# A change to a kernel

A Trainium2 kernel in raw Bass. Each change is traced through the code before it is run; then its result is given, and at the end why.

## The inputs

The reference program's inputs, by name, type and shape:

~~~text
L0_attn_x: float32 [4, 2048, 256]
L0_attn_norm_w: float32 [256]
L0_attn_norm_b: float32 [256]
L0_attn_in_proj_w: float32 [1024, 256]
L0_attn_conv_w_f: float32 [512, 1, 4]
L0_attn_conv_b_f: float32 [512]
L0_attn_x_proj_w_f: float32 [48, 512]
L0_attn_dt_proj_w_f: float32 [512, 16]
L0_attn_dt_proj_b_f: float32 [512]
L0_attn_A_log_f: float32 [512, 16]
L0_attn_D_f: float32 [512]
L0_attn_conv_w_r: float32 [512, 1, 4]
L0_attn_conv_b_r: float32 [512]
L0_attn_x_proj_w_r: float32 [48, 512]
L0_attn_dt_proj_w_r: float32 [512, 16]
L0_attn_dt_proj_b_r: float32 [512]
L0_attn_A_log_r: float32 [512, 16]
L0_attn_D_r: float32 [512]
L0_attn_out_proj_w: float32 [256, 512]
L0_ffn_attn_norm_w: float32 [256]
L0_ffn_ffn_norm_w: float32 [256]
L0_ffn_wq: float32 [256, 256]
L0_ffn_wk: float32 [64, 256]
L0_ffn_wv: float32 [64, 256]
L0_ffn_wo: float32 [256, 256]
L0_ffn_gate_w: float32 [8, 256]
L0_ffn_expert_w: float32 [8, 256, 256]
~~~

## The kernel

This version passes the check below. Parts that the changes do not touch are left out, as marked.

~~~python
import concourse.bass as bass
from concourse import mybir
from contextlib import ExitStack
F32 = mybir.dt.float32
BF16 = mybir.dt.bfloat16
ALU = mybir.AluOpType
ACT = mybir.ActivationFunctionType
AX = mybir.AxisListType
P = 128
C = 256
CK = C // P
CH = 512
TT = CH // P
HEADS, KVH, HD = 16, 4, 16
REP = HEADS // KVH
KW = KVH * HD
NE = 8
DI, DS, DTR = 512, 16, 16
# ... lines 19 to 23 left out
class Phase:
# ... lines 25 to 28 left out
    def sb(self, name, shape, dtype=F32):
        return self.ctx.enter_context(self.nc.sbuf_tensor(f"{self.tag}_{name}", shape, dtype))
    def sem(self, name):
        self.sems.append(self.nc.alloc_semaphore(f"{self.tag}_{name}"))
# ... lines 33 to 44 left out
def hold(eng, sem, value, passed):
    eng.wait_ge(sem, value)
    eng.sem_inc(passed, 1)
# ... lines 48 to 51 left out
def make_constants(nc, ident):
    with Phase(nc, "const") as ph:
        made = ph.sem("made")
        with nc.Block() as block:
            @block.gpsimd
            def _(pool):
                nc.gpsimd.memset(ident[:, :], 0.0).then_inc(made, 1)
                pool.wait_ge(made, 1)
                nc.gpsimd.affine_select(out=ident[:, :], in_=ident[:, :], compare_op=ALU.not_equal, fill=1.0,
                                        base=0, pattern=[[-1, P]], channel_multiplier=1).then_inc(made, 1)
                pool.wait_ge(made, 2)
def ffn_in(nc, tag, psum, ident, x, t_out, qp, kp, v_out, w_norm, wqT, wkT, wvT, B, S):
    NC = S // CH
    n_chunks = B * NC
    STORES = 16 * (TT + 3 * (CK + 1))
    with Phase(nc, tag) as ph:
        sb, sem = ph.sb, ph.sem
# ... lines 69 to 93 left out
        with nc.Block() as block:
            @block.sync
            def _(sp):
# ... lines 97 to 101 left out
                def chunk(i, last):
# ... lines 103 to 113 left out
                    for part, done in enumerate((high, mid, low)):
                        sp.wait_ge(done, 2 * (i + 1))
                        for m in range(CK):
                            heads = bass.ds(b * HEADS + m * (P // HD), P // HD)
                            sp.dma_start(qp[heads, part, :, token], q3[:, part, m, :]).then_inc(stored, 16)
# ... lines 119 to 123 left out
            def _(dve):
                def norm(i):
# ... lines 126 to 128 left out
                    hold(dve, stats, 2 * TT * i + TT, dve_passed)
# ... lines 130 to 143 left out
                    for t in range(TT):
                        nc.vector.tensor_scalar(tn[:, t, :], xs[:, t, :], mv[:, t, 0:1], rs[:, 0, t:t + 1],
                                                ALU.subtract, ALU.mult).then_inc(t_ready, 1)
# ... lines 147 to 151 left out
                def split(i):
                    dve.wait_ge(q_ps, i + 1)
                    dve.wait_ge(high, 2 * i + 1)
                    nc.vector.tensor_tensor(qr[:, :, :], psum[:, 2:4, :], q3[:, 0, :, :], ALU.subtract).then_inc(rest, 1)
                    dve.wait_ge(high, 2 * i + 2)
                    nc.vector.tensor_tensor(kr[:, :], psum[0:KW, 4, :], k3[:, 0, :], ALU.subtract).then_inc(rest, 1)
                    dve.wait_ge(stored, STORES * i)
                    dve.wait_ge(mid, 2 * i + 1)
                    nc.vector.tensor_tensor(q3[:, 2, :, :], qr[:, :, :], q3[:, 1, :, :], ALU.subtract).then_inc(low, 1)
                    dve.wait_ge(mid, 2 * i + 2)
                    nc.vector.tensor_tensor(k3[:, 2, :], kr[:, :], k3[:, 1, :], ALU.subtract).then_inc(low, 1)
                norm(0)
                def chunk(i, last):
                    if not last:
                        norm(i + 1)
                    split(i)
                looped(dve, n_chunks, chunk)
            @block.tensor
            def _(pe):
                pe.wait_ge(w_in, 64)
                def chunk(i, last):
                    pe.wait_ge(aT_sb, CK * i)
                    for t in range(TT):
                        pe.wait_ge(a_ready, TT * i + t + 1)
                        for k in range(CK):
                            ins = nc.tensor.transpose(psum[:, k, t * P:(t + 1) * P], an[:, t, k * P:(k + 1) * P],
                                                      ident[:, :])
                    ins.then_inc(aT_ps, 1)
# ... lines 180 to 182 left out
                    for m in range(CK):
                        for k in range(CK):
                            ins = nc.tensor.matmul(psum[:, 2 + m, :], wq[:, k, m * P:(m + 1) * P], aT[:, k, :],
                                                   start=k == 0, stop=k == CK - 1)
                    ins.then_inc(q_ps, 1)
                    for k in range(CK):
                        ins = nc.tensor.matmul(psum[0:KW, 4, :], wk[:, k, :], aT[:, k, :],
                                               start=k == 0, stop=k == CK - 1)
                    ins.then_inc(k_ps, 1)
                    for t in range(TT):
                        for k in range(CK):
                            ins = nc.tensor.matmul(psum[:, 5, t * KW:(t + 1) * KW], aT[:, k, t * P:(t + 1) * P],
                                                   wv[:, k, :], start=k == 0, stop=k == CK - 1)
                    ins.then_inc(v_ps, 1)
                looped(pe, n_chunks, chunk)
            @block.scalar
            def _(act):
# ... lines 200 to 204 left out
                def chunk(i, last):
                    act.wait_ge(aT_ps, i + 1)
                    act.wait_ge(v_ps, i)
                    for k in range(CK):
                        nc.scalar.activation(aT[:, k, :], psum[:, k, :], ACT.Copy, scale=wn[:, k:k + 1]).then_inc(aT_sb, 1)
# ... lines 210 to 213 left out
                    nc.scalar.activation(q3[:, 0, :, :], psum[:, 2:4, :], ACT.Copy).then_inc(high, 1)
                    act.wait_ge(k_ps, i + 1)
                    nc.scalar.activation(k3[:, 0, :], psum[0:KW, 4, :], ACT.Copy).then_inc(high, 1)
                    act.wait_ge(v_ps, i + 1)
                    nc.scalar.activation(vs[:, :, :], psum[:, 5, 0:TT * KW].rearrange("p (t n) -> p t n", n=KW),
                                         ACT.Copy).then_inc(v_ready, 1)
                    act.wait_ge(rest, 2 * i + 1)
                    nc.scalar.activation(q3[:, 1, :, :], qr[:, :, :], ACT.Copy).then_inc(mid, 1)
                    act.wait_ge(rest, 2 * i + 2)
                    nc.scalar.activation(k3[:, 1, :], kr[:, :], ACT.Copy).then_inc(mid, 1)
                root(0)
                looped(act, n_chunks, chunk)
PARTS = 6 * HD
SROWS = PARTS + 3
VW = 32
NEG = -3.0e38
def attention(nc, tag, psum, ident, qp, kp, v_in, ao, B, S):
# ... lines 231 to 237 stand in the diff
    NB = len(blocks)
    pieces = []
    for i in range(NT_Q):
        for c in range(0, i + 1, TT):
            w = min(TT, i + 1 - c) * P
            per = CH // w
            pieces += [(i, c, w, range(h, h + per)) for h in range(0, REP, per)]
    NP = len(pieces)
    PB = 4
    LAG = 2
    E0, PV0 = 1, PB - 1
    def diag(s):
        qb, kb = blocks[s]
# ... lines 251 to 295 stand in the diff
        K = [sb(f"k{p}", [SROWS, S], BF16) for p in range(NBUF)]
        V = [sb(f"v{p}", [P, S // P, VW]) for p in range(NBUF)]
        E = sb("e", [P, PB, REP, CH])
        O = sb("o", [P, CH])
        on = sb("on", [P, TT, REP, HD])
# ... lines 301 to 310 stand in the diff
        sp_passed, pool_passed, pe_passed = sem("sp_passed"), sem("pool_passed"), sem("pe_passed")
        s_ps, e_ready, masked, pv = sem("s_ps"), sem("e_ready"), sem("masked"), sem("pv")
        o_sb, oT_ps, recip, normed, stored = sem("o_sb"), sem("oT_ps"), sem("recip"), sem("normed"), sem("stored")
        BANK_O = 4
        LOADS = 160
        N_MADE = 3 * NBUF + 2
        def phase_steps(eng, step):
            step(0, 0, True)
            with eng.Fori(0, (N - 1) // NBUF) as j:
                for r in range(1, NBUF + 1):
                    step(j * NBUF + r, r % NBUF, False)
        with nc.Block() as block:
            @block.sync
            def _(sp):
                def load(it, par):
                    q, k, v = Q[par], K[par], V[par]
                    row = 0
                    for n in (3, 2, 1):
                        src = qp[bass.ds(it * REP, REP), 0:n, :, :]
                        sp.dma_start(q[row:row + n * HD, :, :], src.rearrange("h p d t -> (p d) h t")).then_inc(loaded[par], 16)
                        for r in range(n):
                            sp.dma_start(k[row + r * HD:row + (r + 1) * HD, :],
                                         kp[bass.ds(it, 1), 3 - n, :, :].rearrange("o d t -> (o d) t")).then_inc(loaded[par], 16)
# ... lines 334 to 343 stand in the diff
                    sp.dma_start(ao[bass.ds(b * S + qb * CH, CH), bass.ds(g * REP * HD, REP * HD)]
                                 .rearrange("(t p) c -> p t c", p=P),
                                 on[:, :, :, :].rearrange("p t h d -> p t (h d)")).then_inc(stored, 16)
# ... lines 347 to 365 stand in the diff
            def _(pool):
                pool.wait_ge(made, N_MADE)
                nc.gpsimd.affine_select(out=mask[:, :], in_=mask[:, :], compare_op=ALU.is_ge, fill=NEG, base=0,
                                        pattern=[[-1, P]], channel_multiplier=1).then_inc(made, 1)
                def step(it, par, first):
                    for s in range(NB):
                        if diag(s) >= 0:
                            off = diag(s) * P
                            hold(pool, e_ready, E0 + 2 * (it * NB + s + 1), pool_passed)
                            part = E[:, s % PB, :, off:off + P]
                            nc.gpsimd.affine_select(out=part, in_=part, compare_op=ALU.is_ge, fill=0.0, base=0,
                                                    pattern=[[0, REP], [1, P]], channel_multiplier=-1).then_inc(masked, 1)
                phase_steps(pool, step)
            @block.tensor
# ... lines 380 to 421 stand in the diff
                    pe.wait_ge(e_ready, E0 + 2 * (it * NB + s + 1))
                    if diag(s) >= 0:
                        n_diag = sum(diag(z) >= 0 for z in range(s + 1))
                        pe.wait_ge(masked, it * NQB * TT + n_diag)
                    if kb == 0:
                        pe.wait_ge(o_sb, it * NQB + qb)
                    for h in range(REP):
                        ins = nc.tensor.matmul(psum[32 * h:32 * h + VW, BANK_O, off:CH], V[par][:, kb, :],
# ... lines 430 to 453 stand in the diff
                            ins = nc.tensor.matmul(psum[:, h, off:CH], k[:, kb * P:(kb + 1) * P],
# ... lines 455 to 502 stand in the diff
                        for hp in range(2):
                            act.wait_ge(s_ps, 2 * (it * NB + s) + hp + 1)
                            if hp == 0:
                                act.wait_ge(pv, PV0 + it * NB + s - PB + 1)
                            nc.scalar.activation(E[:, s % PB, 2 * hp:2 * hp + 2, off:CH], psum[:, 2 * hp:2 * hp + 2, off:CH],
                                                 ACT.Exp, scale=HD ** -0.5).then_inc(e_ready, 1)
                        if s >= LAG and closes(s - LAG):
# ... lines 510 to 519 stand in the diff
                    act.wait_ge(oT_ps, it * NQB + qb)
                    nc.scalar.activation(O[:, :], psum[:, BANK_O, :], ACT.Copy).then_inc(o_sb, 1)
                phase_steps(act, step)
                output(N - 1, NB - 1)
            @block.vector
            def _(dve):
                for p in range(NBUF):
                    nc.vector.memset(V[p][:, :, HD:VW], 0.0).then_inc(made, 1)
                    nc.vector.memset(K[p][PARTS:SROWS, :], 1.0).then_inc(made, 1)
                dve.wait_ge(made, 2 * NBUF)
                for p in range(NBUF):
# ... lines 531 to 558 stand in the diff
                    dve.wait_ge(stored, 16 * (it * NQB + qb))
                    nc.vector.tensor_tensor(on[:, :, :, :], o[:, :, :, 0:HD],
# ... lines 561 to 584 stand in the diff
    ADDED0 = 6
    with Phase(nc, tag) as ph:
        sb, sem = ph.sb, ph.sem
        aos = sb("aos", [P, TT, C])
        ts = sb("ts", [P, TT, C])
        xs = [sb(f"xs{p}", [P, TT, C]) for p in range(2)]
        h = [sb(f"h{p}", [P, TT, C]) for p in range(2)]
        un = sb("un", [P, TT, C])
        aT = sb("aT", [P, CK, CH])
        uT = [sb(f"uT{p}", [P, CK, CH]) for p in range(2)]
# ... lines 595 to 616 left out
        BANK_A, BANK_O, BANK_L, BANKS_E = 0, 2, 2, (4, 5, 6, 7)
# ... lines 618 to 624 left out
        with nc.Block() as block:
            @block.sync
            def _(sp):
                def load(i, par, first=False):
                    if not first:
                        hold(sp, aT_ps, i, sp_passed)
                        hold(sp, h_ready, 2 * i, sp_passed)
                    sp.dma_start(aos[:, :, :], rows(ao, i)).then_inc(at_in, 16)
                    sp.dma_start(ts[:, :, :], rows(t_in, i)).then_inc(at_in, 16)
                    if not first:
# ... lines 635 to 642 left out
                def step(i, par, nxt):
                    if nxt:
# ... lines 645 to 650 left out
            def _(pool):
# ... lines 652 to 657 left out
            def _(pe):
                pe.wait_ge(w_in, 80)
                def project(i):
                    pe.wait_ge(at_in, 32 * (i + 1))
                    pe.wait_ge(uT_sb, CK * i)
                    for t in range(TT):
                        for k in range(CK):
                            ins = nc.tensor.transpose(psum[:, BANK_A + k, t * P:(t + 1) * P],
                                                      aos[:, t, k * P:(k + 1) * P], ident[:, :])
                    ins.then_inc(aT_ps, 1)
                    pe.wait_ge(aT_sb, CK * (i + 1))
                    pe.wait_ge(l_sb, i)
                    for t in range(TT):
                        o = psum[:, BANK_O + t // 2, (t % 2) * C:(t % 2 + 1) * C]
                        for k in range(CK):
                            ins = nc.tensor.matmul(o, aT[:, k, t * P:(t + 1) * P], wo[:, k, :],
                                                   start=k == 0, stop=k == CK - 1)
                        if t % 2:
                            ins.then_inc(o_ps, 1)
                def gate(i, par):
                    for t in range(TT):
                        pe.wait_ge(u_ready, TT * i + t + 1)
                        for k in range(CK):
                            ins = nc.tensor.transpose(psum[:, BANK_A + k, t * P:(t + 1) * P],
                                                      un[:, t, k * P:(k + 1) * P], ident[:, :])
                    ins.then_inc(uT_ps, 1)
                    pe.wait_ge(uT_sb, CK * (i + 1))
                    for t in range(TT):
                        for k in range(CK):
                            ins = nc.tensor.matmul(psum[:, BANK_L, t * NE:(t + 1) * NE], uT[par][:, k, t * P:(t + 1) * P],
                                                   wg[:, k, :], start=k == 0, stop=k == CK - 1)
                    ins.then_inc(l_ps, 1)
                def experts(i, par, tiles):
                    for t in tiles:
                        for e in range(NP):
                            n = t * NP + e
                            pe.wait_ge(added, ADDED0 + TT * NE * i + 2 * (n - 3))
                            for k in range(CK):
                                ins = nc.tensor.matmul(psum[:, BANKS_E[n % 4], :], uT[par][:, k, t * P:(t + 1) * P],
                                                       we[:, k, 2 * e:2 * e + 2, :], start=k == 0, stop=k == CK - 1)
                            ins.then_inc(e_ps, 1)
                project(0)
                gate(0, 0)
                def step(i, par, nxt):
                    if nxt:
                        project(i + 1)
                    experts(i, par, range(0, TT - 1))
                    if nxt:
# ... lines 706 to 709 left out
            def _(act):
                act.wait_ge(w_in, 80)
                def first(i, par):
                    act.wait_ge(aT_ps, i + 1)
                    act.wait_ge(o_ps, 2 * i)
                    for k in range(CK):
                        nc.scalar.activation(aT[:, k, :], psum[:, BANK_A + k, :], ACT.Copy).then_inc(aT_sb, 1)
# ... lines 717 to 726 left out
                    if not (isinstance(i, int) and i < 2):
                        act.wait_ge(e_ps, TT * NP * (i - 1))
                    for k in range(CK):
                        nc.scalar.activation(uT[par][:, k, :], psum[:, BANK_A + k, :], ACT.Copy, scale=wn[:, k:k + 1]).then_inc(uT_sb, 1)
# ... lines 731 to 733 left out
                first(0, 0)
                def step(i, par, nxt):
                    if nxt:
                        first(i + 1, 1 - par)
                phase_steps(act, step)
            @block.vector
            def _(dve):
# ... lines 741 to 743 left out
                def normalise(i, par):
                    for n in range(2):
                        dve.wait_ge(o_ps, 2 * i + n + 1)
                        dve.wait_ge(at_in, 32 * (i + 1))
                        nc.vector.tensor_tensor(h[par][:, 2 * n:2 * n + 2, :],
                                                psum[:, BANK_O + n, :].rearrange("p (t c) -> p t c", t=2),
                                                ts[:, 2 * n:2 * n + 2, :], ALU.add).then_inc(h_ready, 1)
                    dve.wait_ge(squares, TT * (i + 1))
                    nc.vector.tensor_scalar(va[:, :], ss[:, :], 1.0 / C, 1e-6, ALU.mult, ALU.add).then_inc(small, 1)
                    dve.wait_ge(small, i + 1)
                    nc.vector.reciprocal(ri[:, :], va[:, :]).then_inc(inv_var, 1)
                    dve.wait_ge(roots, i + 1)
                    dve.wait_ge(uT_ps, i)
                    for t in range(TT):
                        nc.vector.tensor_scalar(un[:, t, :], h[par][:, t, :], rs[:, t:t + 1], None, ALU.mult).then_inc(u_ready, 1)
                def choose(i, par):
                    done = [0]
                    def did(ins):
                        ins.then_inc(gated, 1)
# ... lines 763 to 770 left out
                    did(nc.vector.reduce_max(best[:, :], lg[:, :, :], AX.X))
                    did(nc.vector.tensor_copy(sel[:, :, :], best[:, :].unsqueeze(2).to_broadcast([P, TT, NE])))
                    did(nc.vector.tensor_tensor(dl[:, :, :], lg[:, :, :], sel[:, :, :], ALU.subtract))
# ... lines 774 to 817 left out
def mamba_in(nc, tag, psum, ident, x, base, xp, zs, w_norm, b_norm, inT, B, S):
    NC = S // CH
    n_chunks = B * NC
    with Phase(nc, tag) as ph:
        sb, sem = ph.sb, ph.sem
# ... lines 823 to 840 left out
        with nc.Block() as block:
            @block.sync
            def _(sp):
# ... lines 844 to 867 left out
            def _(dve):
# ... lines 869 to 907 left out
            def _(pe):
                pe.wait_ge(w_in, 48)
                def chunk(i, last):
                    pe.wait_ge(aT_sb, CK * i)
                    for t in range(TT):
                        pe.wait_ge(a_ready, TT * i + t + 1)
                        for k in range(CK):
                            ins = nc.tensor.transpose(psum[:, k, t * P:(t + 1) * P], an[:, t, k * P:(k + 1) * P],
# ... lines 916 to 918 left out
                    for m in range(DM):
                        for half, bank, read, made in ((0, 2, x_ready, x_ps), (1, 4, z_ready, z_ps)):
                            if not (isinstance(i, int) and i == 0 and m < 2):
                                pe.wait_ge(read, DM * i + m - 1)
                            at = half * DI + m * P
                            for k in range(CK):
                                ins = nc.tensor.matmul(psum[:, bank + m % 2, :], wi[:, k, at:at + P], aT[:, k, :],
# ... lines 926 to 934 left out
            def _(act):
# ... lines 936 to 954 left out
def mamba_scan(nc, tag, psum, ident, reverse, xp, zs, y_other, y_out, conv_w, conv_b, xprojT, dtT, dt_b, a_log, d_w, B, S):
    NC = S // CH
    N = B * NC
    BC = 2 * DS
# ... lines 959 to 961 left out
    BANK_A = 4
# ... lines 963 to 971 left out
        sb, sem = ph.sb, ph.sem
# ... lines 973 to 1021 left out
                def store(i):
                    hold(sp, y_ready, DM * (i + 1), sp_passed)
                    sp.dma_start(cols(y_out, place(i)), yo[:, :, :]).then_inc(stored, 16)
# ... lines 1025 to 1162 left out
                    def split(at):
                        act.wait_ge(xp_ps, i + 1)
                        act.wait_ge(bc_rest, i)
                        nc.scalar.activation(xd[:, :], psum[0:BC + DTR, at, :], ACT.Copy).then_inc(xd_sb, 1)
                        act.wait_ge(xd_sb, i + 1)
                        nc.scalar.activation(bc[par][0:BC, :], xd[0:BC, :], ACT.Copy).then_inc(bc_high, 1)
# ... lines 1169 to 1254 left out
                    def split():
                        dve.wait_ge(bc_high, i + 1)
                        nc.vector.tensor_tensor(rest[:, :], xd[0:BC, :], bc[par][0:BC, :], ALU.subtract).then_inc(bc_rest, 1)
                        dve.wait_ge(bc_rest, i + 1)
                        nc.vector.tensor_copy(mid0[:, :], rest[:, :]).then_inc(made, 1)
# ... lines 1260 to 1326 left out
        sb, sem = ph.sb, ph.sem
# ... lines 1328 to 1331 left out
        w_in, loaded = sem("w_in"), [sem("loaded_even"), sem("loaded_odd")]
# ... lines 1333 to 1378 left out
def macaron_block(nc, x, out, f, m, B, S):
    NT, N = B * S, B * S // CH
# ... lines 1381 to 1391 left out
        psum = ctx.enter_context(nc.psum_tensor("psum", [P, 8, CH], F32))
        ident = ctx.enter_context(nc.sbuf_tensor("ident", [P, P], F32))
# ... lines 1394 to 1405 left out
def kernel(**inputs):
# ... lines 1407 to 1410 left out
    B, S, _ = a["L0_attn_x"].shape
    turned = lambda w: np.ascontiguousarray(np.swapaxes(w, -1, -2))
# ... lines 1413 to 1437 left out
~~~

## The check

Each version is built for the chip and then run in the instruction-level simulator with its race detector on. The run must end, and the outputs must be finite and agree with the reference within bounds. A version can fail by a data race, a semaphore race, a deadlock, NaN or inf, wrong values, a read of memory that it has not written, or a refusal by the build. The simulator fills memory that was never written with NaN and refuses most reads of bytes that still belong to an earlier tile. The race detector takes semaphore waits and drains, with what follows from them, as order. Queue order serves between TensorE's matmuls and transposes, except in the row-tile case below; on another engine it does not order a compute instruction's write after an earlier compute instruction's read, whatever the distance. It also counts as data races, when nothing orders them, two engines on one PSUM bank and 32-partition quadrant, reads included; two matmuls from different row tiles of one tiling mode into one bank and quadrant; and two Pool instructions in which different Q7 cores both read or both write the same 16 partitions, the cores being counted from each operand's start partition. A wait on an engine's compute instruction covers its earlier compute instructions. Most reads of SBUF or PSUM bytes last written under another tensor's name are refused, padding included.

## Change 1, to the kernel above

~~~diff
--- before.py
+++ after.py
@@ -231,7 +231,6 @@
     NT_Q = S // P
     NQB = S // CH
     N = B * KVH
-    MROWS = REP * NT_Q
     NBUF = 3
     assert N > 1 and (N - 1) % NBUF == 0
     blocks = [(qb, kb) for qb in range(NQB) for kb in range(TT * (qb + 1))]
@@ -251,45 +250,72 @@
         return kb - TT * qb
     def closes(s):
         return s >= 0 and blocks[s][1] == TT * (blocks[s][0] + 1) - 1
-    M_END = NB - 5 if NB >= 10 else 1
-    M_TURN = M_END
-    M_MID = M_TURN + 1
-    span = [CH - max(diag(s), 0) * P + 64 for s in range(NB)]
-    cost = [w * len(heads) + 90 for _, _, w, heads in pieces]
-    before = [0]
-    for s in range(NB):
-        due = sum(cost) * sum(span[:s + 1]) / sum(span[:M_END])
-        n = before[-1]
-        while n < NP and sum(cost[:n + 1]) <= due + 1:
-            n += 1
-        before.append(n)
-    assert before[M_END] == NP
-    share = [pieces[before[s]:before[s + 1]] for s in range(NB)]
-    uses = []
-    for s in range(NB):
-        uses += [("piece", n) for n in range(before[s], before[s + 1])]
+    HALF = NT_Q // 2
+    MR = REP * HALF
+    NP0 = sum(i < HALF for i, _, _, _ in pieces)
+    s_half = next(s for s in range(NB) if blocks[s][0] == NQB // 2)
+    D = max(1, s_half - 4)
+    width = [CH - max(diag(s), 0) * P for s in range(NB)]
+    def back_close(s):
         back = s - LAG - 1
         if back >= 0 and closes(back):
-            uses += [("out", blocks[back][0])]
-        elif back < 0 and closes(NB + back):
-            uses += [("out", NQB - 1)]
-        uses += [("max", 0)] * (s == M_TURN)
-    uses += [("gap", 0)] * (-len(uses) % 3)
-    place = {use: n for n, use in enumerate(uses)}
-    turn_bank = lambda use: 5 + place[use] % 3
+            return blocks[back][0]
+        if back < 0 and closes(NB + back):
+            return NQB - 1
+        return None
+    def spread(todo, steps, beside):
+        work = [w * len(heads) + 64 for _, _, w, heads in (pieces[n] for n in todo)]
+        room = [7 * width[s] + 400 for s in steps]
+        total, got, cum, out = sum(work) + sum(beside[s] for s in steps), 0, 0, []
+        used = 0
+        for k, s in enumerate(steps):
+            used += beside[s]
+            due = total * sum(room[:k + 1]) / sum(room)
+            n = got
+            while n < len(todo) and used + work[n] <= due + 1:
+                used += work[n]
+                n += 1
+            if s == steps[-1]:
+                n = len(todo)
+            out.append(todo[got:n])
+            got = n
+        return out
+    beside = [900 * (back_close(s) is not None) for s in range(NB)]
+    steps = list(range(NB))
+    turned = [0]
+    for s in steps:
+        turned.append(turned[-1] + 7 * width[s] + 400)
+    PUTS = 16 * 3 * REP
+    T = NP - NP * turned[D] // turned[NB]
+    assert NP0 < T < NP
+    head = spread(list(range(T)), steps[D:], beside)
+    tails = {False: spread(list(range(T, NP)), steps[:D], beside), True: spread(list(range(NP0, NP)), steps[:D], beside)}
+    F0 = D + next(k for k, todo in enumerate(head) if NP0 - 1 in todo)
+    TURN1, TURN0 = D, max(F0, D) + 1
+    assert TURN0 + 1 < NB
+    def share(first, s):
+        return [("tail", n) for n in tails[first][s]] if s < D else [("head", n) for n in head[s - D]]
+    U = {}
+    for first in (False, True):
+        uses = []
+        for s in range(NB):
+            uses += share(first, s)
+            qb = back_close(s)
+            if qb is not None and not (first and s <= LAG):
+                uses += [("out", qb)]
+            uses += [("max", 1)] * (s == TURN1) + [("max", 0)] * (s == TURN0)
+        U[first] = [("gap", 0)] * (-len(uses) % 3) + uses
+    place = {first: {use: n for n, use in enumerate(U[first])} for first in U}
+    turn_bank = lambda first, use: 5 + place[first][use] % 3
     def out_of(it, qb):
         return it - 1 if qb == NQB - 1 else it
-    def used_before(it, use):
-        n = place[use] - 3
-        for _ in range(len(uses)):
-            at, kind = (it, uses[n]) if n >= 0 else (it - 1, uses[n + len(uses)])
-            early = isinstance(it, int) and ((kind[0] == "out" and out_of(at, kind[1]) < 0) or at < -1 or (at == -1 and kind[0] == "out"))
-            if kind[0] != "gap" and not early:
-                return at, kind
-            n -= 3
-            if n < -len(uses):
-                return None
-        return None
+    def used_before(first, it, use):
+        n = place[first][use] - 3
+        if n >= 0 and U[first][n][0] != "gap":
+            return it, U[first][n]
+        if first:
+            return None
+        return it - 1, U[False][-3:][place[first][use] % 3]
     with Phase(nc, tag) as ph:
         sb, sem = ph.sb, ph.sem
         Q = [sb(f"q{p}", [SROWS, REP, S], BF16) for p in range(NBUF)]
@@ -301,10 +327,10 @@
         rec = sb("rec", [P, TT, REP])
         mask = sb("mask", [P, P], BF16)
         identb = sb("identb", [P, P], BF16)
-        mx = sb("mx", [P, REP, NT_Q, NQB])
-        nm = sb("nm", [P, MROWS])
-        m3 = sb("m3", [MROWS, 3, P], BF16)
-        mr = sb("mr", [MROWS, P])
+        mx = sb("mx", [P, REP, 2, HALF, NQB])
+        nm = sb("nm", [P, REP, HALF])
+        m3 = sb("m3", [MR, 3, P], BF16)
+        mr = sb("mr", [MR, P])
         made, loaded = sem("made"), [sem(f"loaded{p}") for p in range(NBUF)]
         m_ps, m_red, n_max, mT_ps = sem("m_ps"), sem("m_red"), sem("n_max"), sem("mT_ps")
         m_high, m_rest, m_mid, m_low, m_in = sem("m_high"), sem("m_rest"), sem("m_mid"), sem("m_low"), sem("m_in")
@@ -334,10 +360,12 @@
                         row += n * HD
                     sp.dma_start(v[:, :, 0:HD], v_in[bass.ds(it, 1), :, :].rearrange("o (n p) d -> p (o n) d", p=P)
                                  ).then_inc(loaded[par], 16)
-                def put_maxima(it, par):
+                def put_maxima(it, par, g):
                     for p_ in range(3):
-                        sp.wait_ge((m_high, m_mid, m_low)[p_], it + 1)
-                        sp.dma_start(Q[par][PARTS + p_:PARTS + p_ + 1, :, :], m3[:, p_, :]).then_inc(m_in, 16)
+                        sp.wait_ge((m_high, m_mid, m_low)[p_], 2 * it + g + 1)
+                        for h in range(REP):
+                            sp.dma_start(Q[par][PARTS + p_:PARTS + p_ + 1, h, g * HALF * P:(g + 1) * HALF * P],
+                                         m3[h * HALF:(h + 1) * HALF, p_, :]).then_inc(m_in, 16)
                 def store(it, qb):
                     b, g = it // KVH, it % KVH
                     sp.wait_ge(normed, it * NQB + qb + 1)
@@ -347,19 +375,24 @@
                 sp.wait_ge(made, N_MADE + 1)
                 for it in range(NBUF - 1):
                     load(it, it)
-                put_maxima(0, 0)
+                put_maxima(0, 0, 0)
                 def step(it, par, first):
                     if not first:
                         store(it - 1, NQB - 1)
                         hold(sp, pv, PV0 + it * NB, sp_passed)
                     load((it + 2) % N, (par + 2) % NBUF)
-                    for qb in range(NQB - 1):
-                        store(it, qb)
-                    put_maxima(it + 1, (par + 1) % NBUF)
+                    for s in range(NB):
+                        if s == TURN1 + 1:
+                            put_maxima(it, par, 1)
+                        if s == TURN0 + 1:
+                            put_maxima(it + 1, (par + 1) % NBUF, 0)
+                        qb = back_close(s)
+                        if qb is not None and qb < NQB - 1:
+                            store(it, qb)
                 phase_steps(sp, step)
                 store(N - 1, NQB - 1)
                 sp.wait_ge(stored, 16 * NQB * N)
-                sp.wait_ge(m_in, 48 * (N + 1))
+                sp.wait_ge(m_in, PUTS * (2 * N + 1))
                 for p in range(NBUF):
                     sp.wait_ge(loaded[p], LOADS * len(range(p, N + 2, NBUF)))
             @block.gpsimd
@@ -380,42 +413,41 @@
             def _(pe):
                 pe.sem_inc(pv, PV0)
                 pe.wait_ge(made, N_MADE + 1)
-                def bank_is_free(it, use):
-                    found = used_before(it, use)
+                def bank_is_free(first, it, use):
+                    found = used_before(first, it, use)
                     if found is None:
                         return
                     at, (kind, n) = found
-                    if kind == "piece":
+                    if kind == "tail":
+                        pe.wait_ge(m_red, at * NP + n + 1)
+                    elif kind == "head":
                         pe.wait_ge(m_red, (at + 1) * NP + n + 1)
                     elif kind == "out":
                         pe.wait_ge(normed, out_of(at, n) * NQB + n + 1)
                     elif kind == "max":
-                        pe.wait_ge(m_high, at + 2)
-                        pe.wait_ge(m_rest, at + 2)
-                def maxima(it, par, first, todo, beside=True):
+                        pe.wait_ge(m_high, 2 * (at + 1 - n) + n + 1)
+                        pe.wait_ge(m_rest, 2 * (at + 1 - n) + n + 1)
+                def maximum(par, n, turn):
                     q, k = Q[par], K[par]
-                    if first == 0 and todo:
-                        pe.wait_ge(loaded[par], LOADS * (it // NBUF + 1))
-                    for n, (i, c, w, heads) in enumerate(todo, first):
-                        turn = turn_bank(("piece", n))
-                        if beside:
-                            bank_is_free(it - 1, ("piece", n))
-                        else:
-                            same = [j for j in range(n) if turn_bank(("piece", j)) == turn]
-                            if same:
-                                pe.wait_ge(m_red, same[-1] + 1)
-                        for j, h in enumerate(heads):
-                            at = psum[:, turn, j * w:(j + 1) * w]
-                            is_diag = c + TT > i
-                            ins = nc.tensor.matmul(at, q[0:PARTS, h, i * P:(i + 1) * P], k[0:PARTS, c * P:c * P + w],
-                                                   start=True, stop=not is_diag)
-                            if is_diag:
-                                ins = nc.tensor.matmul(psum[:, turn, (j + 1) * w - P:(j + 1) * w], identb[:, :], mask[:, :],
-                                                       start=False, stop=True)
-                        ins.then_inc(m_ps, 1)
-                def turn_maxima(it):
-                    hold(pe, n_max, it + 1, pe_passed)
-                    nc.tensor.transpose(psum[0:MROWS, turn_bank(("max", 0)), 0:P], nm[:, :], ident[:, :]).then_inc(mT_ps, 1)
+                    i, c, w, heads = pieces[n]
+                    for j, h in enumerate(heads):
+                        at = psum[:, turn, j * w:(j + 1) * w]
+                        is_diag = c + TT > i
+                        ins = nc.tensor.matmul(at, q[0:PARTS, h, i * P:(i + 1) * P], k[0:PARTS, c * P:c * P + w],
+                                               start=True, stop=not is_diag)
+                        if is_diag:
+                            ins = nc.tensor.matmul(psum[:, turn, (j + 1) * w - P:(j + 1) * w], identb[:, :], mask[:, :],
+                                                   start=False, stop=True)
+                    ins.then_inc(m_ps, 1)
+                def maxima(first, it, par, todo):
+                    for kind, n in todo:
+                        if (kind, n) == ("head", 0):
+                            pe.wait_ge(loaded[(par + 1) % NBUF], LOADS * ((it + 1) // NBUF + 1))
+                        bank_is_free(first, it, (kind, n))
+                        maximum(par if kind == "tail" else (par + 1) % NBUF, n, turn_bank(first, (kind, n)))
+                def turn_maxima(it, g, turn):
+                    hold(pe, n_max, 2 * it + g + 1, pe_passed)
+                    nc.tensor.transpose(psum[0:MR, turn, 0:P], nm[:, :, :].rearrange("p h i -> p (h i)"), ident[:, :]).then_inc(mT_ps, 1)
                 def weighted(it, par, s):
                     qb, kb = blocks[s]
                     off = max(diag(s), 0) * P
@@ -430,24 +462,29 @@
                                                E[:, s % PB, h, off:CH], start=kb == 0, stop=closes(s),
                                                tile_position=(0, 32 * h))
                     ins.then_inc(pv, 1)
-                def turn_output(it, qb, at):
+                def turn_output(it, qb, turn):
                     pe.wait_ge(o_sb, it * NQB + qb + 1)
-                    if at is not None:
-                        bank_is_free(at, ("out", qb))
-                    for t in range(TT):
-                        ins = nc.tensor.transpose(psum[:, turn_bank(("out", qb)), t * P:(t + 1) * P], O[:, t * P:(t + 1) * P], ident[:, :])
+                    for t in range(TT):
+                        ins = nc.tensor.transpose(psum[:, turn, t * P:(t + 1) * P], O[:, t * P:(t + 1) * P], ident[:, :])
                     ins.then_inc(oT_ps, 1)
-                for s in range(NB):
-                    maxima(0, 0, before[s], share[s], beside=False)
-                turn_maxima(0)
+                pe.wait_ge(loaded[0], LOADS)
+                for n in range(NP0):
+                    if n >= 3:
+                        pe.wait_ge(m_red, n - 2)
+                    maximum(0, n, 5 + n % 3)
+                turn_maxima(0, 0, 5)
+                pe.wait_ge(m_high, 1)
+                pe.wait_ge(m_rest, 1)
                 def step(it, par, first):
                     q, k = Q[par], K[par]
-                    nxt = (par + 1) % NBUF
                     last = (par + 2) % NBUF
-                    pe.wait_ge(m_in, 48 * (it + 1))
                     for s in range(NB):
                         qb, kb = blocks[s]
                         off = max(diag(s), 0) * P
+                        if s == 0:
+                            pe.wait_ge(m_in, PUTS * (2 * it + 1))
+                        if s == s_half:
+                            pe.wait_ge(m_in, PUTS * (2 * it + 2))
                         def score(h):
                             if h % 2 == 0:
                                 pe.wait_ge(e_ready, E0 + 2 * (it * NB + s) + h // 2 - 1)
@@ -455,48 +492,51 @@
                                                    q[:, h, qb * CH + off:(qb + 1) * CH], start=True, stop=True)
                             if h % 2:
                                 ins.then_inc(s_ps, 1)
-                        cut = [before[s] + len(share[s]) * n // 4 for n in range(5)]
+                        todo = share(first, s)
+                        cut = [len(todo) * n // 4 for n in range(5)]
                         def some_maxima(n):
-                            maxima(it + 1, nxt, cut[n], pieces[cut[n]:cut[n + 1]])
+                            maxima(first, it, par, todo[cut[n]:cut[n + 1]])
                         score(0)
                         score(1)
                         some_maxima(0)
                         score(2)
+                        some_maxima(1)
                         score(3)
-                        some_maxima(1)
                         some_maxima(2)
                         if s >= LAG:
                             weighted(it, par, s - LAG)
                         elif not first:
                             weighted(it - 1, last, NB + s - LAG)
                         some_maxima(3)
-                        back = s - LAG - 1
-                        if back >= 0 and closes(back):
-                            turn_output(it, blocks[back][0], it)
-                        elif back < 0 and closes(NB + back) and not first:
-                            turn_output(it - 1, NQB - 1, it)
-                        if s == M_TURN:
-                            bank_is_free(it, ("max", 0))
-                            turn_maxima(it + 1)
+                        out = back_close(s)
+                        if out is not None and not (first and s <= LAG):
+                            bank_is_free(first, it, ("out", out))
+                            turn_output(out_of(it, out), out, turn_bank(first, ("out", out)))
+                        if s == TURN1:
+                            bank_is_free(first, it, ("max", 1))
+                            turn_maxima(it, 1, turn_bank(first, ("max", 1)))
+                        if s == TURN0:
+                            bank_is_free(first, it, ("max", 0))
+                            turn_maxima(it + 1, 0, turn_bank(first, ("max", 0)))
                 phase_steps(pe, step)
                 for s in range(NB - LAG, NB):
                     weighted(N - 1, (N - 1) % NBUF, s)
-                pe.wait_ge(m_red, (N + 1) * NP)
-                pe.wait_ge(m_rest, N + 1)
+                pe.wait_ge(m_red, N * NP + T)
+                pe.wait_ge(m_rest, 2 * N + 1)
                 pe.wait_ge(normed, N * NQB - 1)
-                turn_output(N - 1, NQB - 1, None)
+                turn_output(N - 1, NQB - 1, 5)
             @block.scalar
             def _(act):
-                def split_high(it):
-                    act.wait_ge(mT_ps, it + 1)
-                    act.wait_ge(m_in, 48 * it)
-                    nc.scalar.activation(m3[:, 0, :], psum[0:MROWS, turn_bank(("max", 0)), 0:P], ACT.Copy).then_inc(m_high, 1)
-                def split_middle(it):
-                    act.wait_ge(m_rest, it + 1)
+                def split_high(it, g, turn):
+                    act.wait_ge(mT_ps, 2 * it + g + 1)
+                    act.wait_ge(m_in, PUTS * (2 * it + g))
+                    nc.scalar.activation(m3[:, 0, :], psum[0:MR, turn, 0:P], ACT.Copy).then_inc(m_high, 1)
+                def split_middle(it, g):
+                    act.wait_ge(m_rest, 2 * it + g + 1)
                     nc.scalar.activation(m3[:, 1, :], mr[:, :], ACT.Copy).then_inc(m_mid, 1)
                 act.sem_inc(e_ready, E0)
-                split_high(0)
-                split_middle(0)
+                split_high(0, 0, 5)
+                split_middle(0, 0)
                 def step(it, par, first):
                     for s in range(NB):
                         off = max(diag(s), 0) * P
@@ -510,10 +550,14 @@
                             output(it, s - LAG)
                         elif s < LAG and closes(NB + s - LAG) and not first:
                             output(it - 1, NB + s - LAG)
-                        if s == M_TURN:
-                            split_high(it + 1)
-                        if s == M_MID:
-                            split_middle(it + 1)
+                        if s == TURN1:
+                            split_high(it, 1, turn_bank(first, ("max", 1)))
+                        if s == TURN1 + 1:
+                            split_middle(it, 1)
+                        if s == TURN0:
+                            split_high(it + 1, 0, turn_bank(first, ("max", 0)))
+                        if s == TURN0 + 1:
+                            split_middle(it + 1, 0)
                 def output(it, s):
                     qb = blocks[s][0]
                     act.wait_ge(pv, PV0 + it * NB + s + 1)
@@ -531,28 +575,30 @@
                     nc.vector.memset(V[p][:, :, HD:HD + 1], 1.0).then_inc(made, 1)
                 nc.vector.memset(mask[:, :], 0.0).then_inc(made, 1)
                 nc.vector.tensor_copy(identb[:, :], ident[:, :]).then_inc(made, 1)
-                nc.vector.memset(mx[:, :, :, :], NEG).then_inc(recip, 1)
-                def reduce(it, first, todo):
-                    for n, (i, c, w, heads) in enumerate(todo, first):
-                        dve.wait_ge(m_ps, it * NP + n + 1)
-                        if n == 0:
-                            dve.wait_ge(n_max, it)
-                        nc.vector.reduce_max(mx[:, heads[0]:heads[-1] + 1, i, c // TT],
-                                             psum[:, turn_bank(("piece", n)), 0:len(heads) * w].rearrange("p (h w) -> p h w", w=w),
-                                             AX.X).then_inc(m_red, 1)
-                def negate(it):
-                    dve.wait_ge(m_red, (it + 1) * NP)
-                    dve.wait_ge(mT_ps, it)
-                    nc.vector.tensor_reduce(nm[:, :], mx[:, :, :, :].rearrange("p h i c -> p (h i) c"), AX.X, ALU.max,
-                                            negate=True).then_inc(n_max, 1)
-                def split(it):
-                    dve.wait_ge(m_high, it + 1)
-                    nc.vector.tensor_tensor(mr[:, :], psum[0:MROWS, turn_bank(("max", 0)), 0:P], m3[:, 0, :], ALU.subtract).then_inc(m_rest, 1)
-                    dve.wait_ge(m_mid, it + 1)
+                nc.vector.memset(mx[:, :, :, :, :], NEG).then_inc(recip, 1)
+                def reduce(it, n, turn):
+                    i, c, w, heads = pieces[n]
+                    dve.wait_ge(m_ps, it * NP + n + 1)
+                    if n == 0 and not (isinstance(it, int) and it == 0):
+                        dve.wait_ge(n_max, 2 * it - 1)
+                    if n == NP0:
+                        dve.wait_ge(n_max, 2 * it)
+                    nc.vector.reduce_max(mx[:, heads[0]:heads[-1] + 1, i // HALF, i % HALF, c // TT],
+                                         psum[:, turn, 0:len(heads) * w].rearrange("p (h w) -> p h w", w=w),
+                                         AX.X).then_inc(m_red, 1)
+                def negate(it, g):
+                    dve.wait_ge(m_red, it * NP + (NP if g else NP0))
+                    dve.wait_ge(mT_ps, 2 * it + g)
+                    nc.vector.tensor_reduce(nm[:, :, :], mx[:, :, g, :, :], AX.X, ALU.max, negate=True).then_inc(n_max, 1)
+                def split_rest(it, g, turn):
+                    dve.wait_ge(m_high, 2 * it + g + 1)
+                    nc.vector.tensor_tensor(mr[:, :], psum[0:MR, turn, 0:P], m3[:, 0, :], ALU.subtract).then_inc(m_rest, 1)
+                def split_low(it, g):
+                    dve.wait_ge(m_mid, 2 * it + g + 1)
                     nc.vector.tensor_tensor(m3[:, 2, :], mr[:, :], m3[:, 1, :], ALU.subtract).then_inc(m_low, 1)
-                def normalise(it, qb):
+                def normalise(it, qb, turn):
                     dve.wait_ge(oT_ps, it * NQB + qb + 1)
-                    o = psum[:, turn_bank(("out", qb)), :].rearrange("p (t h d) -> p t h d", t=TT, h=REP)
+                    o = psum[:, turn, :].rearrange("p (t h d) -> p t h d", t=TT, h=REP)
                     dve.wait_ge(normed, it * NQB + qb)
                     nc.vector.reciprocal(rec[:, :, :], o[:, :, :, HD]).then_inc(recip, 1)
                     dve.wait_ge(recip, it * NQB + qb + 2)
@@ -561,24 +607,32 @@
                                             rec[:, :, :].unsqueeze(3).to_broadcast([P, TT, REP, HD]), ALU.mult
                                             ).then_inc(normed, 1)
                 dve.wait_ge(recip, 1)
-                for s in range(NB):
-                    reduce(0, before[s], share[s])
-                negate(0)
-                split(0)
+                for n in range(NP0):
+                    reduce(0, n, 5 + n % 3)
+                negate(0, 0)
+                split_rest(0, 0, 5)
+                split_low(0, 0)
                 def step(it, par, first):
                     for s in range(NB):
-                        reduce(it + 1, before[s], share[s])
-                        back = s - LAG - 1
-                        if back >= 0 and closes(back):
-                            normalise(it, blocks[back][0])
-                        elif back < 0 and closes(NB + back) and not first:
-                            normalise(it - 1, NQB - 1)
-                        if s == M_END - 1:
-                            negate(it + 1)
-                        if s == M_MID:
-                            split(it + 1)
+                        if s == TURN1 + 1:
+                            split_rest(it, 1, turn_bank(first, ("max", 1)))
+                        if s == TURN0 + 1:
+                            split_rest(it + 1, 0, turn_bank(first, ("max", 0)))
+                        for kind, n in share(first, s):
+                            reduce(it if kind == "tail" else it + 1, n, turn_bank(first, (kind, n)))
+                        out = back_close(s)
+                        if out is not None and not (first and s <= LAG):
+                            normalise(out_of(it, out), out, turn_bank(first, ("out", out)))
+                        if s == D - 1:
+                            negate(it, 1)
+                        if s == F0:
+                            negate(it + 1, 0)
+                        if s == TURN1 + 1:
+                            split_low(it, 1)
+                        if s == TURN0 + 1:
+                            split_low(it + 1, 0)
                 phase_steps(dve, step)
-                normalise(N - 1, NQB - 1)
+                normalise(N - 1, NQB - 1, 5)
 def ffn_out(nc, tag, psum, ident, ao, t_in, x, x_out, w_norm, woT, gateT, expT, n_chunks):
     NP = NE // 2
     GATE = 13
~~~

### Trace

1. Hunks in order.
 - Planning: MROWS goes. HALF, MR, NP0, s_half, D, T, F0, TURN1 and TURN0 arrive, with `share`, `U`, `place` and `used_before` keyed by `first`. They rotate PSUM banks 5 to 7.
 - Tiles: mx is [P,REP,2,HALF,NQB]; nm shrinks to MR columns, m3 and mr to MR rows.
 - SP: `put_maxima` per half, 12 DMAs, PUTS = 192; stores are issued in s order.
 - PE: `bank_is_free`, `maximum`, `maxima`, `turn_maxima(it, g, turn)`, a new prologue, `m_in` waits at s=0 and s_half, a new tail.
 - ACT: `split_high` and `split_middle` per half.
 - DVE: reduce, negate, split_rest, split_low, and normalise with a bank.

2. Sizes. S=1024 serves for hand runs. NT_Q=8, NQB=2, NB=12, HALF=4, MR=16. Pieces for i<4: 1+2+4+4, so NP0=11; i=4..7 give 5+6+8+8=27, so NP=38. s_half=4, D=1. turned[1]=3984 and turned[12]=37056, so T=38-4=34, and 11<34<38 holds. Head work is 18560+1800=20360 over room 33072. Piece 10 needs 6724 used, so cumulative room 10921, first reached at s=5 (14544). F0=5, TURN1=1, TURN0=6, and 7<12 holds. At S=2048: D=8, s_half=12, TURN1=8, T=114, and F0 falls well after 12.

3. Piece counting. The prologue issues 0..10 of item 0. Step 0 issues tails 11..37, then heads 0..33 of item 1. Step 1 issues tails 34..37 of item 1, then heads of item 2. DVE waits `m_ps, it * NP + n + 1` with it for tails and it+1 for heads, which is consecutive. The last count is N*NP+T, which equals PE's final wait.

4. Does a bank get rewritten before its reader ends? Gaps go in front, so each step's uses end on a multiple of three and the next step starts at bank 5. For place-3 below zero or on a gap, `used_before` takes `U[False][-3:][place % 3]`, the same bank. After step 0 the previous list was U[True], but its last uses are the same heads (the lists differ only in early tails and the early out). A tail waits at*NP+n+1, a head (at+1)*NP+n+1, max 1 waits 2at+2, max 0 waits 2at+3, on both m_high and m_rest. These match the producers.

5. First step, `return None`. Prologue piece 10 is in bank 6, 9 in 5, 8 in 7. `turn_maxima(0, 0, 5)` holds n_max>=1, and negate(0,0) waits `m_red` 11, so all three banks have been read. Bank 5 then holds the transpose; PE waits m_high 1 and m_rest 1. Clear.

6. PE use order in a step is share, out, max; U is built as share, out, max 1, max 0. DVE also reduces the share before normalise. Orders agree.

7. mx and nm. Item it+1's piece 0 waits n_max 2(it+1)-1 = 2it+1, which is negate(it,0). Piece NP0 waits 2it+2, which is negate(it,1). Each negate reads only its g half and waits `m_red` first. nm's overwrite waits mT_ps 2it+g, the previous transpose. Columns c//TT never written keep NEG from the memset, ordered by `dve.wait_ge(recip, 1)`. Output [P,REP,HALF] matches the input reduced along X.

8. Row layout. nm flattens to h*HALF+i, so m3 row h*HALF+i. The put moves m3 rows h*HALF to (h+1)*HALF, P each, into head h at column g*HALF*P. With NQB even, HALF*P=512*(NQB/2), so s<s_half reads only half 0. The source is [HALF,P] and the destination [1,HALF*P], equal counts; the removed call likewise folded MROWS x P into one partition row, and both are plain contiguous copies in the same order.

9. Are m3 and mr safe? split_high(2it+g) waits `m_in, PUTS * (2 * it + g)`, every earlier put landed. Each put triple waited for high, mid and low, so split_low's reads of mr and m3 precede the next m_high, which split_rest waits for. This gives DVE its own write-after-read order on mr without relying on queue order.

10. Could `m_in` be met by a mix of puts? The Trainium skill's DMA page warns that two in-flight DMAs on one semaphore can fill a count. Put (it+1,0) needs m_high 2it+3, which ACT gives only after the full 192*(2it+2). Put (it,1) needs the full 192*(2it+1). No wait counts a later put's early increments.

11. Q races. Put (it,1) writes partitions 96..98, upper columns, while scores read lower columns of each head: disjoint. Maxima read rows 0..95. The old users of Q[par] and Q[par+1] (items it-3, it-2) are behind SP's `hold(sp, pv, PV0 + it * NB, ...)`. Load it+2 overwrites item it-1's buffer, whose tails and scores precede those pv increments on PE. Dropped `loaded` waits: head 0 waits for the next buffer; tails reuse that wait; the prologue waits loaded[0].

12. Deadlock, S=1024, middle step.
 - s=0: tails, and negate(it,1) at the end on DVE.
 - s=1: PE transposes max 1; ACT runs output(it-1,NB-1), then split_high.
 - s=2: DVE split_rest, reduces, normalise(it-1,1), split_low. ACT split_middle follows its exps. SP stores (it-1,1), passes the pv hold (met at PE s=1), then puts (it,1).
 - s=4: PE waits 192*(2it+2), whose causes all lie before s=4.
 - s=5: negate(it+1,0), needing mT_ps 2it+2 from s=1.
 - s=6: out 0, then max 0; SP stores (it,0), ordered ahead of its s=7 put.
No cycle. At S=2048 the put at s=9 still precedes PE's s=12 wait.

13. Tail. High and rest counts: g=0 for items 0..N, g=1 for 0..N-1, total 2N+1, matching `m_rest` and the `m_in` wait. Bank 5 is free for the final output after m_red, m_rest and normed. SBUF use shrinks.

14. No fault is found. The riskiest new access is PE's score at s_half reading Q columns put mid-step, closed by `pe.wait_ge(m_in, PUTS * (2 * it + 2))`. Remaining doubt is how the builder takes the reshaped puts. A pass is expected.

Verdict before the run: it passes the check (chance of passing: 86 in 100).

### Result

The version passed the check. It also gave the right result on a Trainium2 chip.

## Why change 1 passed

A near version deadlocked:

~~~text
DeadlockException: Deadlock detected!
simulate(): machine quiescent with 53 timeline(s) still parked — deadlock:
  core 0 I-1099: parked on SemWait { wait: SyncWait { sync_type: semaphore, id: 117, ant_name: Some("ffn1_att_e_ready"), wait_mode: sem_ge_imm, wait_value: Some(23), wait_reg: None }, receive_overhead_ns: 8 }
  core 0 I-2092: parked on SemWait { wait: SyncWait { sync_type: semaphore, id: 109, ant_name: Some("ffn1_att_m_rest"), wait_mode: sem_ge_imm, wait_value: Some(2), wait_reg: None }, receive_overhead_ns: 29 }
  core 0 I-608: parked on SemWait { wait: SyncWait { sync_type: semaphore, id: 110, ant_name: Some("ffn1_att_m_mid"), wait_mode: 
~~~

From that version to this one:

~~~diff
--- before.py
+++ after.py
@@ -591,7 +591,8 @@
                     dve.wait_ge(mT_ps, 2 * it + g)
                     nc.vector.tensor_reduce(nm[:, :, :], mx[:, :, g, :, :], AX.X, ALU.max, negate=True).then_inc(n_max, 1)
-                def split(it, g, turn):
+                def split_rest(it, g, turn):
                     dve.wait_ge(m_high, 2 * it + g + 1)
                     nc.vector.tensor_tensor(mr[:, :], psum[0:MR, turn, 0:P], m3[:, 0, :], ALU.subtract).then_inc(m_rest, 1)
+                def split_low(it, g):
                     dve.wait_ge(m_mid, 2 * it + g + 1)
                     nc.vector.tensor_tensor(m3[:, 2, :], mr[:, :], m3[:, 1, :], ALU.subtract).then_inc(m_low, 1)
@@ -610,7 +611,12 @@
                     reduce(0, n, 5 + n % 3)
                 negate(0, 0)
-                split(0, 0, 5)
+                split_rest(0, 0, 5)
+                split_low(0, 0)
                 def step(it, par, first):
                     for s in range(NB):
+                        if s == TURN1 + 1:
+                            split_rest(it, 1, turn_bank(first, ("max", 1)))
+                        if s == TURN0 + 1:
+                            split_rest(it + 1, 0, turn_bank(first, ("max", 0)))
                         for kind, n in share(first, s):
                             reduce(it if kind == "tail" else it + 1, n, turn_bank(first, (kind, n)))
@@ -623,7 +629,7 @@
                             negate(it + 1, 0)
                         if s == TURN1 + 1:
-                            split(it, 1, turn_bank(first, ("max", 1)))
+                            split_low(it, 1)
                         if s == TURN0 + 1:
-                            split(it + 1, 0, turn_bank(first, ("max", 0)))
+                            split_low(it + 1, 0)
                 phase_steps(dve, step)
                 normalise(N - 1, NQB - 1, 5)
~~~

The tightest place is the step after `TURN1`. The max transpose is the last use of its step, so the third use after it takes the same bank, and PE first runs `pe.wait_ge(m_rest, 2 * (at + 1 - n) + n + 1)`. In this version DVE meets it by running `split_rest(it, 1, ...)` before the `reduce` calls of step `TURN1 + 1`. It needs only `m_high`, which ACT gives at the end of step `TURN1`.

The near version ran `split(it, 1, ...)` after the reduces. DVE waited on `m_ps` for a piece that PE would issue only after `m_rest`, and `m_rest` came from the later `split`.

The message shows `m_rest` parked at 2, which fits PE's bank wait with at=0, n=1, and also ACT's wait in `split_middle(0, 1)`. It does not name the engines or the closing `m_ps` wait, so those are likely. `e_ready` 23 fits Pool's hold at s=10. With S=2048, `TURN1` is 8 and step 9 has about four pieces; its third is issued after `score(3)`, which leaves `e_ready` at 21.

The rule comes from the code: engines run their queues in order, so the instruction that frees a bank must not stand behind one that needs the bank refilled. `split_low` may stay late, since no bank wait names `m_low`.

The trace in hindsight. The forecast was right. Step 12 decided it. It lists "DVE split_rest, reduces" in the right order and finds no cycle, but never joins that order to the `m_rest` wait which step 4 counted, so the place most prone to deadlock was closed without its reason. Step 14 named the `m_in` wait as the riskiest instead.

At S=2048 `NP0` is 38; piece 37 needs 21764 used, and the amount due reaches about 22762 at s=18, so `F0` is 18 and `TURN0` is 19, as step 2's "well after 12" has it. `TURN0 + 1 < NB` holds. T=34, F0=5 for S=1024 and, for S=2048, T=114 recount correctly.

Steps 2 and 12 ran mostly on a guessed S=1024. There step 2 has only one piece, so the third use after max 1 comes in step 3, behind the near version's `split(it, 1, ...)`. The values 2 and 23 therefore do not fit S=1024, while they fit S=2048. The pass settles the doubt about the reshaped puts for the sizes run.

To carry over. When PSUM banks rotate among different uses of a software-pipelined loop, take each bank-reuse wait and check that the instruction releasing it stands, in its own engine's order, before any instruction that waits for work issued after that wait.
